# A change to a kernel

A Trainium2 kernel in raw Bass. Each change is traced through the code before it is run; then its result is given, and at the end why.

## The inputs

From the reference program:

~~~python
kernel_name = 'mk_gnn_ffn_d1_gnn_r8_bf09d8'
~~~

The reference program's inputs, by name, type and shape:

~~~text
x: float32 [6250, 256]
src: int32 [100000]
dst: int32 [100000]
L0_gnn_W: float32 [256, 256]
L0_gnn_att_src: float32 [8, 32]
L0_gnn_att_dst: float32 [8, 32]
L0_gnn_bias: float32 [256]
L0_gnn_ln_scale: float32 [256]
L0_gnn_ln_bias: float32 [256]
L0_ffn_gate_w: float32 [256, 8]
L0_ffn_gate_b: float32 [8]
L0_ffn_w1: float32 [8, 256, 1024]
L0_ffn_b1: float32 [8, 1024]
L0_ffn_w2: float32 [8, 1024, 256]
L0_ffn_b2: float32 [8, 256]
~~~

## The kernel

This version passes the check below. Parts that the changes do not touch are left out, as marked.

~~~python
from contextlib import ExitStack
import concourse.bass as bass
from concourse import mybir
P = 128
F32 = mybir.dt.float32
I32 = mybir.dt.int32
ACT = mybir.ActivationFunctionType
ALU = mybir.AluOpType
AX_X = mybir.AxisListType.X
HEADS, HC = 8, 32
GC = HC + 1
SUB = 2
STEP = SUB * P
UN = 4
NJ = SUB * UN
NA = 4
PH = 4
PAD_NODE = 9999
BIG = 1.0e30
SLOPE = 0.2
EPS = 1e-5
FAR = 1 << 20
FMAX = 3.4028234663852886e38
def wait_for(eng, sem, count):
    if isinstance(count, int) and count <= 0:
        return
    eng.wait_ge(sem, count)
def own(eng, carrier):
    eng.sem_inc(carrier, 1)
# ... lines 30 to 47 left out
def build(nc, x, ed, dstp, W, att_s, att_d, bias, ln_s, ln_b, gate_w, gate_b, w1, b1, w2, b2, out):
    N, D = x.shape
    E = ed.shape[0] - 2 * STEP
    NB = -(-N // P)
    TAIL = N - (NB - 1) * P
    ROW = HEADS * GC
    NX = gate_w.shape[1]
    F = w1.shape[2]
    CAP = -(-5 * N // (4 * NX))
    SL = -(-CAP // P) * P
    NSTEP = (E + NB * (STEP - 1)) // STEP
    NBATCH = -(-NSTEP // UN)
    TS = 4 * P
    assert NBATCH * UN <= TS and D == HEADS * HC
    EC = dstp.shape[1]
    KD = D // P
    FC = F // P
    table = nc.dram_tensor("table", [NB * P, ROW], F32).ap()
    sched_e = nc.dram_tensor("sched_e", [P, TS // P], I32).ap()
    sched_b = nc.dram_tensor("sched_b", [P, TS // P], I32).ap()
    sched_f = nc.dram_tensor("sched_f", [P, TS // P], F32).ap()
    xbuf = nc.dram_tensor("xbuf", [NX * SL, D], F32).ap()
    ybuf = nc.dram_tensor("ybuf", [NX * SL, D], F32).ap()
    with ExitStack() as ctx:
        def sb(name, shape, dt=F32):
            return ctx.enter_context(nc.sbuf_tensor(name, shape, dt))
        def sem(name):
            return ctx.enter_context(nc.semaphore(name))
        bank = [ctx.enter_context(nc.psum_tensor(f"bank{i}", [P, 512], F32)) for i in range(8)]
        x_sb = sb("x_sb", [P, NB, D])
        acc = sb("acc", [P, NB * ROW])
        G = sb("G", [P, PH, NJ * ROW])
        oh = sb("oh", [P, 2, NJ, P])
        ohT = sb("ohT", [P, 2, NJ, P])
        adst = sb("adst", [P, NB * HEADS])
        mv = sb("mv", [P, NB, 2])
        rstd = sb("rstd", [P, NB])
        ident = sb("ident", [P, P])
        iota_n = sb("iota_n", [P, P])
        ones = sb("ones", [P, P])
        is_last_p = sb("is_last_p", [P, 1])
# ... lines 89 to 94 left out
        with ExitStack() as c1:
            def sb1(name, shape, dt=F32):
                return c1.enter_context(nc.sbuf_tensor(name, shape, dt))
            def sem1(name):
                return ctx.enter_context(nc.semaphore(name))
# ... lines 100 to 313 left out
        with ExitStack() as c2:
            def sb2(name, shape, dt=F32):
                return c2.enter_context(nc.sbuf_tensor(name, shape, dt))
            def sem2(name):
                return ctx.enter_context(nc.semaphore(name))
            H1 = UN + 1
            ei = sb2("ei", [P, PH, NJ, 4], I32)
            nl = sb2("nl", [P, NJ, 2])
            drel = sb2("drel", [P, 2, NJ])
            dist = sb2("dist", [P, NA, P])
            mk = sb2("mk", [P, 2, NJ * HEADS])
            scm = sb2("scm", [P, 2, NJ * HEADS])
            mT = sb2("mT", [NJ * HEADS, P])
            fm = sb2("fm", [NJ * HEADS, P])
            lm = sb2("lm", [P, NJ, HEADS + 1])
            t8 = sb2("t8", [P, NJ])
            cand = sb2("cand", [P, NJ, HEADS])
            cm = sb2("cm", [P, UN, HEADS])
            zb = sb2("zb", [P, UN, HEADS])
            zc = sb2("zc", [P, HEADS, H1])
            blk = sb2("blk", [P, TS])
            mk5 = sb2("mk5", [P, HEADS, H1])
            dm = sb2("dm", [P, 2, 2 * HEADS, H1])
            mold = sb2("mold", [P, HEADS, UN])
            dfm = sb2("dfm", [P, 2, HEADS, UN])
            so = sb2("so", [P, 2, HEADS, UN])
# ... lines 340 to 344 left out
            scaled = sb2("scaled", [P, ROW])
            s_ei = [sem2(f"s_ei{r}") for r in range(PH)]
            s_g = [sem2(f"s_g{r}") for r in range(PH)]
            a_sc, a_mk, a_oh, a_so, a_ex, a_d, a_dist, a_one, a_acc = (
                sem2("a_" + n) for n in "sc mk oh so ex d dist one acc".split())
            p_tr, p_oh, p_fm, p_nm, p_de, p_agg = (sem2("p_" + n) for n in "tr oh fm nm de agg".split())
            d_tab, d_pre, d_drel, d_mk, d_oh, d_scan, d_lm, d_mk5, d_c, d_al, d_msg, d_sc, d_acc = (
                sem2("d_" + n) for n in "tab pre drel mk oh scan lm mk5 c al msg sc acc".split())
            N_C, N_AL = 9, 4
            bTR, bOH, bNM, bDE, bAG = bank[0], bank[1:3], bank[3], bank[4], bank[5:7]
            def G4(r):
                return G[:, r, :].rearrange("p (j h g) -> p j h g", j=NJ, g=GC)
            block = c2.enter_context(nc.Block())
            def schedule_regs(eng, tab, regs, t, top):
                eng.load(regs, tab[0:1, bass.ds(t * UN, UN)])
                return [eng.snap(q, min_val=0, max_val=top) for q in regs]
            @block.sync
            def _(sp):
                regs = [sp.alloc_register(f"sp_e{u}") for u in range(UN)]
                def load_edges(t, r, n):
                    e0 = schedule_regs(sp, etab, regs, t, E)
                    wait_for(sp, s_g[r], 16 * NJ * n)
                    own(sp, gate_sp)
                    wait_for(sp, d_drel, t - PH + 1)
                    own(sp, gate_sp)
                    for u in range(UN):
                        sp.dma_start(ei[:, r, u * SUB:(u + 1) * SUB, :].rearrange("p s c -> p (s c)"),
                                     ed[bass.ds(e0[u], STEP), :].rearrange("(p s) c -> p (s c)", s=SUB)).then_inc(s_ei[r], 16)
                slots(sp, NBATCH, PH, [(0, load_edges)])
            @block.gpsimd
            def _(pool):
                def gather(t, r, n):
                    pool.wait_ge(s_ei[r], 16 * UN * (n + 1))
                    own(pool, gate)
                    if not (isinstance(t, int) and t < PH):
                        pool.wait_ge(p_agg, UN * (t - PH + 1))
                        own(pool, gate)
                    for j in range(NJ):
                        pool.indirect_dma_start(G[:, r, j * ROW:(j + 1) * ROW], None, table,
                                                bass.IndirectOffsetOnAxis(ei[:, r, j, 0:1], 0)).then_inc(s_g[r], 16)
                slots(pool, NBATCH, PH, [(0, gather)])
            @block.scalar
            def _(act):
                regs_d = [act.alloc_register(f"act_d{u}") for u in range(UN)]
                regs_a = [act.alloc_register(f"act_a{u}") for u in range(UN)]
                def scale_old(t, r, n):
                    act.wait_ge(d_c, N_C * (t + 1))
                    wait_for(act, d_sc, UN * (t - 1))
                    act.activation(so[:, r % 2], dfm[:, r % 2], ACT.Exp).then_inc(a_so, 1)
                def take_asrc(t, r, n):
                    act.wait_ge(s_g[r], 16 * NJ * (n + 1))
                    wait_for(act, d_al, N_AL * (t - 1))
                    act.copy(scm[:, r % 2].rearrange("p (j h) -> p j h", h=HEADS), G4(r)[:, :, :, HC]).then_inc(a_sc, 1)
                def exps(t, r, n):
                    act.wait_ge(d_al, N_AL * (t + 1))
                    act.activation(G4(r)[:, :, :, HC], a4[:, :, :], ACT.Exp).then_inc(a_ex, 1)
                def copy_mask(t, r, n):
                    act.wait_ge(p_tr, t + 1)
                    wait_for(act, d_scan, t)
                    act.copy(mT[:, :], bTR[0:NJ * HEADS, P:2 * P]).then_inc(a_mk, 1)
                def copy_oht(half):
                    def f(t, r, n):
                        act.wait_ge(p_oh, 2 * t + half + 1)
                        if half == 0:
                            wait_for(act, p_de, t - 1)
                        act.copy(ohT[:, r % 2, half * 4:half * 4 + 4, :].rearrange("p j e -> p (j e)"),
                                 bOH[half][:, :]).then_inc(a_oh, 1)
                    return f
                def take_adst(t, r, n):
                    b = schedule_regs(act, btab, regs_d, t, NB - 1)
                    wait_for(act, p_de, t - 1)
                    for u in range(UN):
                        o = act.copy(dm[:, r % 2, 0:HEADS, u + 1], adst[:, bass.ds(b[u] * HEADS, HEADS)])
                    o.then_inc(a_d, 1)
                def one_hots(t, r, n):
                    act.wait_ge(d_drel, t + 1)
                    wait_for(act, a_one, t)
                    for i in range(NA):
                        o = act.activation(dist[:, i, :], iota_n[:, :], ACT.Abs, scale=-1.0,
                                           bias=drel[:, r % 2, NJ - NA + i:NJ - NA + i + 1])
                    o.then_inc(a_dist, 1)
                def one_hots_out(t, r, n):
                    act.wait_ge(a_dist, t + 1)
                    wait_for(act, p_agg, UN * (t - 1))
                    act.activation(oh[:, r % 2, NJ - NA:NJ, :], dist[:, :, :], ACT.Relu, scale=-1.0, bias=1.0).then_inc(a_one, 1)
                def keep(us):
                    def f(t, r, n):
                        b = schedule_regs(act, btab, regs_a, t, NB - 1)
                        for u in us:
                            act.wait_ge(d_acc, UN * t + u + 1)
                            wait_for(act, a_acc, UN * t + u)
                            own(act, gate_act)
                            act.copy(acc[:, bass.ds(b[u] * ROW, ROW)], cur[:, u % 2, :]).then_inc(a_acc, 1)
                    return f
                slots(act, NBATCH, PH, [(1, scale_old), (0, take_asrc), (0, one_hots), (0, one_hots_out), (1, exps), (2, keep([2, 3])),
                                        (0, copy_mask), (0, take_adst), (0, copy_oht(0)), (0, copy_oht(1)),
                                        (1, keep([0, 1]))])
            @block.tensor
            def _(pe):
                def spread(t, r, n):
                    pe.wait_ge(a_oh, 2 * t + 2)
                    pe.wait_ge(d_c, N_C * t + 7)
                    pe.wait_ge(a_d, t + 1)
                    wait_for(pe, d_al, N_AL * t)
                    for j in range(NJ):
                        mm = pe.matmul(bDE[:, j * 16:j * 16 + 16], ohT[:, r % 2, j, :], dm[:, r % 2, :, j // SUB + 1],
                                       start=True, stop=True)
                    mm.then_inc(p_de, 1)
                def turn(t, r, n):
                    wait_for(pe, d_lm, t)
                    pe.wait_ge(a_sc, t + 1)
                    pe.wait_ge(d_mk, t + 1)
                    own(pe, gate_pe)
                    pe.transpose(bTR[0:NJ * HEADS, 0:P], scm[:, r % 2], ident[:, :])
                    pe.transpose(bTR[0:NJ * HEADS, P:2 * P], mk[:, r % 2], ident[:, :]).then_inc(p_tr, 1)
                def turn_oh(half):
                    def f(t, r, n):
                        if half == 0:
                            pe.wait_ge(d_oh, t + 1)
                        else:
                            pe.wait_ge(a_one, t + 1)
                        wait_for(pe, a_oh, 2 * (t - 1) + half + 1)
                        for j in range(4):
                            mm = pe.transpose(bOH[half][:, j * P:(j + 1) * P], oh[:, r % 2, half * 4 + j, :], ident[:, :])
                        mm.then_inc(p_oh, 1)
                    return f
                def turn_max(t, r, n):
                    pe.wait_ge(d_scan, t + 1)
                    own(pe, gate_pe)
                    pe.transpose(bTR[:, 2 * P:2 * P + NJ * HEADS], fm[:, :], ident[0:NJ * HEADS, 0:NJ * HEADS]).then_inc(p_fm, 1)
                def node_max(t, r, n):
                    pe.wait_ge(d_lm, t + 1)
                    pe.wait_ge(d_oh, t + 1)
                    pe.wait_ge(a_one, t + 1)
                    wait_for(pe, d_c, N_C * t)
                    for j in range(NJ):
                        mm = pe.matmul(bNM[:, j * 9:j * 9 + 9], oh[:, r % 2, j, :], lm[:, j, :], start=True, stop=True)
                    mm.then_inc(p_nm, 1)
                def total(u):
                    def f(t, r, n):
                        pe.wait_ge(d_msg, UN * t + u + 1)
                        wait_for(pe, d_acc, UN * t + u - 1)
                        for s in range(SUB):
                            j = u * SUB + s
                            mm = pe.matmul(bAG[u % 2][:, 0:ROW], oh[:, r % 2, j, :], G[:, r, j * ROW:(j + 1) * ROW],
                                           start=(s == 0), stop=(s == SUB - 1))
                        mm.then_inc(p_agg, 1)
                    return f
                slots(pe, NBATCH, PH, [(1, spread), (0, turn), (1, total(0)), (0, turn_max), (0, turn_oh(0)), (1, total(1)),
                                       (0, node_max), (0, turn_oh(1)), (1, total(2)), (1, total(3))])
            @block.vector
            def _(dve):
                dve.memset(cur[:, :, :], 0.0).then_inc(d_tab, 1)
                dve.memset(dm[:, 1, :, :], -BIG).then_inc(d_tab, 1)
                dve.memset(mk5[:, :, 0], -BIG).then_inc(d_tab, 1)
                dve.memset(blk[:, 0:1], 1.0).then_inc(d_tab, 1)
                dve.tensor_tensor(blk[:, 1:TS], bbase[:, 1:TS], bbase[:, 0:TS - 1], ALU.not_equal).then_inc(d_tab, 1)
                dve.wait_ge(d_tab, 5)
                dve.tensor_scalar(blk[:, :], blk[:, :], -BIG, None, ALU.mult).then_inc(d_tab, 1)
                dve.wait_ge(d_tab, 6)
                def edge_marks(t, r, n):
                    e = ei[:, r]
                    dve.wait_ge(s_ei[r], 16 * UN * (n + 1))
# ... lines 508 to 510 left out
                    dve.tensor_tensor(drel[:, r % 2, :].rearrange("p (u s) -> p u s", s=SUB),
                                      e[:, :, 2].rearrange("p (u s) -> p u s", s=SUB),
                                      bbase[:, bass.ds(t * UN, UN)].unsqueeze(2).to_broadcast([P, UN, SUB]),
                                      ALU.subtract).then_inc(d_drel, 1)
                    dve.tensor_copy(mk5[:, :, 1:H1], blk[:, bass.ds(t * UN, UN)].unsqueeze(1).to_broadcast([P, HEADS, UN])).then_inc(d_mk5, 1)
                    wait_for(dve, p_tr, t - 1)
                    dve.wait_ge(d_pre, 2 * t + 1)
                    dve.tensor_scalar(mk[:, r % 2].rearrange("p (j h) -> p j h", h=HEADS),
                                      nl[:, :, 0].unsqueeze(2).to_broadcast([P, NJ, HEADS]), -BIG, None, ALU.mult).then_inc(d_mk, 1)
                    wait_for(dve, p_nm, t)
                    dve.tensor_scalar(lm[:, :, HEADS], nl[:, :, 1], is_last_p[:, 0:1], None, ALU.max).then_inc(d_pre, 1)
                def one_hots(t, r, n):
                    dve.wait_ge(d_drel, t + 1)
                    wait_for(dve, p_agg, UN * (t - 1))
                    for j in range(NJ - NA):
                        o = dve.tensor_scalar(oh[:, r % 2, j, :], iota_n[:, :], drel[:, r % 2, j:j + 1], None, ALU.is_equal)
                    o.then_inc(d_oh, 1)
                def alphas(t, r, n):
                    de = bDE[:, 0:NJ * 16].rearrange("p (j c) -> p j c", c=16)
                    dve.wait_ge(p_de, t + 1)
                    dve.tensor_tensor(a1[:, :, :], scm[:, r % 2].rearrange("p (j h) -> p j h", h=HEADS),
                                      de[:, :, 0:HEADS], ALU.add).then_inc(d_al, 1)
                    dve.wait_ge(d_al, N_AL * t + 1)
                    dve.scalar_tensor_tensor(a2[:, :, :], a1[:, :, :], SLOPE, a1[:, :, :], ALU.mult, ALU.max).then_inc(d_al, 1)
                    dve.wait_ge(d_al, N_AL * t + 2)
                    dve.tensor_tensor(a3[:, :, :], a2[:, :, :], de[:, :, HEADS:16], ALU.subtract).then_inc(d_al, 1)
                    dve.wait_ge(d_al, N_AL * t + 3)
                    wait_for(dve, a_ex, t)
                    dve.tensor_scalar(a4[:, :, :], a3[:, :, :], 0.0, None, ALU.min).then_inc(d_al, 1)
                def scan(t, r, n):
                    dve.wait_ge(a_mk, t + 1)
                    wait_for(dve, p_fm, t)
                    dve.tensor_tensor_scan(fm[:, :], mT[:, :], bTR[0:NJ * HEADS, 0:P], -BIG, ALU.add, ALU.max).then_inc(d_scan, 1)
                def last_max(t, r, n):
                    dve.wait_ge(p_fm, t + 1)
                    dve.wait_ge(d_pre, 2 * (t + 1))
                    dve.tensor_tensor(lm[:, :, 0:HEADS],
                                      bTR[:, 2 * P:2 * P + NJ * HEADS].rearrange("p (j h) -> p j h", h=HEADS),
                                      lm[:, :, HEADS].unsqueeze(2).to_broadcast([P, NJ, HEADS]), ALU.mult).then_inc(d_lm, 1)
                nm = bNM[:, 0:NJ * 9].rearrange("p (j c) -> p j c", c=9)
                def presence(t, r, n):
                    dve.wait_ge(p_nm, t + 1)
                    dve.tensor_scalar(t8[:, :], nm[:, :, HEADS], BIG, -BIG, ALU.mult, ALU.add).then_inc(d_c, 1)
                    wait_for(dve, d_c, N_C * t)
                    dve.tensor_copy(zc[:, :, 0], dm[:, (r + 1) % 2, HEADS:, UN]).then_inc(d_c, 1)
                def candidates(t, r, n):
                    dve.wait_ge(d_c, N_C * t + 2)
                    dve.tensor_tensor(cand[:, :, :], nm[:, :, 0:HEADS], t8[:, :].unsqueeze(2).to_broadcast([P, NJ, HEADS]),
                                      ALU.add).then_inc(d_c, 1)
                def of_superstep(t, r, n):
                    dve.wait_ge(d_c, N_C * t + 3)
                    cs = cand[:, :, :].rearrange("p (u s) h -> p u s h", s=SUB)
                    dve.tensor_tensor(cm[:, :, :], cs[:, :, 0, :], cs[:, :, 1, :], ALU.max).then_inc(d_c, 1)
                def with_adst(t, r, n):
                    dve.wait_ge(d_c, N_C * t + 4)
                    dve.wait_ge(a_d, t + 1)
                    dve.tensor_tensor(zb[:, :, :], cm[:, :, :], dm[:, r % 2, 0:HEADS, 1:H1].rearrange("p h u -> p u h"),
                                      ALU.add).then_inc(d_c, 1)
                def leaky(t, r, n):
                    dve.wait_ge(d_c, N_C * t + 5)
                    dve.scalar_tensor_tensor(zc[:, :, 1:H1].rearrange("p h u -> p u h"), zb[:, :, :], SLOPE, zb[:, :, :],
                                             ALU.mult, ALU.max).then_inc(d_c, 1)
                def running(t, r, n):
                    dve.wait_ge(d_c, N_C * t + 6)
                    dve.wait_ge(d_mk5, t + 1)
                    wait_for(dve, p_de, t - 1)
                    dve.tensor_tensor_scan(dm[:, r % 2, HEADS:, :].rearrange("p h u -> p (h u)"),
                                           mk5[:, :, :].rearrange("p h u -> p (h u)"),
                                           zc[:, :, :].rearrange("p h u -> p (h u)"), -BIG, ALU.add, ALU.max).then_inc(d_c, 1)
                def before(t, r, n):
                    dve.wait_ge(d_c, N_C * t + 7)
                    dve.tensor_tensor(mold[:, :, :], dm[:, r % 2, HEADS:, 0:UN], mk5[:, :, 1:H1], ALU.add).then_inc(d_c, 1)
                def change(t, r, n):
                    dve.wait_ge(d_c, N_C * t + 8)
                    wait_for(dve, a_so, t - 1)
                    dve.tensor_tensor(dfm[:, r % 2], mold[:, :, :], dm[:, r % 2, HEADS:, 1:H1], ALU.subtract).then_inc(d_c, 1)
                def weigh(u):
                    def f(t, r, n):
                        if u == 0:
                            dve.wait_ge(a_ex, t + 1)
                        g = G4(r)[:, u * SUB:(u + 1) * SUB].rearrange("p s h g -> p (s h) g")
                        dve.tensor_tensor(g[:, :, 0:HC], g[:, :, 0:HC], g[:, :, HC:GC].to_broadcast([P, SUB * HEADS, HC]),
                                          ALU.mult).then_inc(d_msg, 1)
                    return f
                def rescale(u):
                    def f(t, r, n):
                        if u == 0:
                            dve.wait_ge(a_so, t + 1)
                        wait_for(dve, d_acc, UN * t + u)
                        dve.tensor_tensor(scaled[:, :].rearrange("p (h g) -> p h g", g=GC),
                                          cur[:, (u + 1) % 2, :].rearrange("p (h g) -> p h g", g=GC),
                                          so[:, r % 2, :, u:u + 1].to_broadcast([P, HEADS, GC]), ALU.mult).then_inc(d_sc, 1)
                    return f
                def add_new(u):
                    def f(t, r, n):
                        dve.wait_ge(d_sc, UN * t + u + 1)
                        dve.wait_ge(p_agg, UN * t + u + 1)
                        wait_for(dve, a_acc, UN * t + u - 1)
                        dve.tensor_tensor(cur[:, u % 2, :], scaled[:, :], bAG[u % 2][:, 0:ROW], ALU.add).then_inc(d_acc, 1)
                    return f
                slots(dve, NBATCH, PH, [
                    (2, rescale(2)), (1, alphas), (2, add_new(2)), (0, edge_marks), (0, one_hots),
                    (2, rescale(3)), (1, weigh(0)), (2, add_new(3)), (1, weigh(1)), (0, scan), (1, rescale(0)), (1, weigh(2)),
                    (0, last_max), (1, weigh(3)), (1, add_new(0)), (0, presence), (1, rescale(1)), (0, candidates),
                    (0, of_superstep), (1, add_new(1)), (0, with_adst), (0, leaky), (0, running), (0, before), (0, change)])
        rw = sb("rw", [P, NB])
        gidx = sb("gidx", [P, NB], I32)
        with ExitStack() as c3:
            def sb3(name, shape, dt=F32):
                return c3.enter_context(nc.sbuf_tensor(name, shape, dt))
            def sem3(name):
                return ctx.enter_context(nc.semaphore(name))
# ... lines 623 to 637 left out
            NE = NB * NX
# ... lines 639 to 665 left out
            def _(sp):
                for i, a in enumerate((bias, ln_s, ln_b)):
                    sp.dma_start(biasT[:, i, :], a.rearrange("(o d) -> o d", o=1).to_broadcast([P, D])).then_inc(s_par, 16)
                sp.dma_start(gw[:, :, :], gate_w.rearrange("(k p) e -> p k e", p=P)).then_inc(s_par, 16)
                sp.dma_start(gb[:, :], gate_b.rearrange("(o d) -> o d", o=1).to_broadcast([P, NX])).then_inc(s_par, 16)
# ... lines 671 to 857 left out
        with ExitStack() as c4:
            def sem4(name):
                return ctx.enter_context(nc.semaphore(name))
            CH = SL // 2
            MT = CH // P
            NI = 2 * NX
# ... lines 864 to 873 left out
            b1s = c4.enter_context(nc.sbuf_tensor("b1s", [P, NX * FC], F32))
            b2s = c4.enter_context(nc.sbuf_tensor("b2s", [P, NX * D], F32))
# ... lines 876 to 882 left out
            def _(sp):
                sp.dma_start(b1s[:, :], b1).then_inc(s_b, 16)
                sp.dma_start(b2s[:, :], b2.rearrange("(o e) d -> o (e d)", o=1).to_broadcast([P, NX * D])).then_inc(s_b, 16)
                def load(t, r, n):
                    wait_for(sp, m_t, t - 3)
                    sp.dma_start(xe[r].rearrange("p (m d) -> p m d", m=MT),
                                 xbuf[bass.ds(t * CH, CH), :].rearrange("(m p) d -> p m d", p=P)).then_inc(s_xe[r], 16)
                    if r % 2 == 0:
                        e = 2 * n + r // 2
                        wait_for(sp, m_y, MT * (t - 2))
                        sp.dma_start(w1s[r // 2], w1[bass.ds(e, 1)].rearrange("o (k p) f -> p (o k) f", p=P)).then_inc(s_wt[r // 2], 16)
                        sp.dma_start(w2s[r // 2], w2[bass.ds(e, 1)].rearrange("o (c p) d -> p (o c) d", p=P)).then_inc(s_wt[r // 2], 16)
                slots(sp, NI, 4, [(0, load)])
            @block.gpsimd
            def _(pool):
                def store(t, r, n):
                    pool.wait_ge(m_yo, MT * (t + 1))
                    own(pool, gate)
                    pool.dma_start(ybuf[bass.ds(t * CH, CH), :].rearrange("(m p) d -> p m d", p=P), yo[r % 2]).then_inc(s_yo[r % 2], 16)
                slots(pool, NI, 4, [(0, store)])
                for i in range(2):
                    pool.wait_ge(s_yo[i], 16 * (NI // 2))
# ... lines 905 to 935 left out
            def _(act):
                act.wait_ge(s_b, 32)
                def relu(t, r, n):
                    wait_for(act, m_y, MT * (t - 1))
                    for c in range(FC):
                        act.wait_ge(m_h, FC * t + c + 1)
                        e = 2 * n + r // 2
                        own(act, gate_act)
                        act.activation(h1[r % 2][:, c, :], bank[2 + c % 4][:, 0:CH], ACT.Relu,
                                       bias=b1s[:, bass.ds(e * FC + c, 1)]).then_inc(m_relu, 1)
                slots(act, NI, 4, [(0, relu)])
# ... lines 947 to 966 left out
        with ExitStack() as c5:
            def sem5(name):
                return ctx.enter_context(nc.semaphore(name))
            NG = 4
# ... lines 971 to 982 left out
            def _(pool):
                for t in range(NB):
                    i = t % NG
                    if t >= NG:
                        pool.wait_ge(k_w, t - NG + 1)
                    pool.indirect_dma_start(yg[i], None, ybuf, bass.IndirectOffsetOnAxis(gidx[:, t:t + 1], 0)).then_inc(s_yg[i], 16)
            @block.scalar
            def _(act):
                def weigh_y(t, r, n):
                    act.wait_ge(s_yg[r], 16 * (n + 1))
                    wait_for(act, k_o, t - NG + 1)
                    own(act, gate_act)
                    act.activation(yw[r], yg[r], ACT.Copy, scale=rw[:, bass.ds(t, 1)]).then_inc(k_w, 1)
                slots(act, NB, NG, [(0, weigh_y)])
# ... lines 997 to 1015 left out
                def total(t, r, n):
                    dve.wait_ge(k_q, t + 1)
                    wait_for(dve, s_res[r], 16 * n)
                    dve.tensor_tensor(res[r], yw[r], tile(x_sb, t), ALU.add).then_inc(k_o, 1)
                slots(dve, NB, NG, [(0, masks), (1, replace), (2, replace_nan), (3, total)])
            @block.sync
            def _(sp):
                def store(t, r, n):
                    sp.wait_ge(k_o, t + 1)
                    sp.dma_start(out[bass.ds(t * P, P), :], res[r]).then_inc(s_res[r], 16)
                slots(sp, NB - 1, NG, [(0, store)])
                sp.wait_ge(k_o, NB)
                sp.dma_start(out[(NB - 1) * P:N, :], res[(NB - 1) % NG][0:TAIL, :]).then_inc(s_res[(NB - 1) % NG], 16)
                for i in range(NG):
                    sp.wait_ge(s_res[i], 16 * len(range(i, NB, NG)))
def kernel(**inputs):
# ... lines 1032 to 1049 left out
    aps = {k: nc.dram_tensor("in_" + k, a.shape, mybir.dt.from_np(a.dtype), kind="ExternalInput").ap() for k, a in arrays.items()}
    o = nc.dram_tensor("out", [arrays["x"].shape[0], arrays["x"].shape[1]], F32, kind="ExternalOutput").ap()
# ... lines 1052 to 1055 left out
~~~

## The check

Each version is built for the chip and then run in the instruction-level simulator with its race detector on. The run must end, and the outputs must be finite and agree with the reference within bounds. A version can fail by a data race, a semaphore race, a deadlock, NaN or inf, wrong values, a read of memory that it has not written, or a refusal by the build. The simulator fills memory that was never written with NaN and refuses most reads of bytes that still belong to an earlier tile.

## Change 1, to the kernel above

~~~diff
--- before.py
+++ after.py
@@ -4,16 +4,19 @@
 P = 128
 F32 = mybir.dt.float32
 I32 = mybir.dt.int32
+BF16 = mybir.dt.bfloat16
 ACT = mybir.ActivationFunctionType
 ALU = mybir.AluOpType
 AX_X = mybir.AxisListType.X
 HEADS, HC = 8, 32
 GC = HC + 1
-SUB = 2
+SUB = 4
 STEP = SUB * P
-UN = 4
+UN = 2
 NJ = SUB * UN
 NA = 4
+NQ = 4
+PW = NJ // NQ
 PH = 4
 PAD_NODE = 9999
 BIG = 1.0e30
@@ -316,16 +319,23 @@
                 return c2.enter_context(nc.sbuf_tensor(name, shape, dt))
             def sem2(name):
                 return ctx.enter_context(nc.semaphore(name))
+            ohTb, ohb = (ohT[:, i].rearrange("p j e -> p (j e)").bitcast(BF16).rearrange("p (r j e) -> p r j e", r=2, j=NJ)
+                         for i in range(2))
             H1 = UN + 1
             ei = sb2("ei", [P, PH, NJ, 4], I32)
             nl = sb2("nl", [P, NJ, 2])
             drel = sb2("drel", [P, 2, NJ])
             dist = sb2("dist", [P, NA, P])
             mk = sb2("mk", [P, 2, NJ * HEADS])
-            scm = sb2("scm", [P, 2, NJ * HEADS])
+            scm = sb2("scm", [P, PH, NJ * HEADS])
             mT = sb2("mT", [NJ * HEADS, P])
             fm = sb2("fm", [NJ * HEADS, P])
-            lm = sb2("lm", [P, NJ, HEADS + 1])
+            lm = sb2("lm", [P, NJ, HEADS])
+            lmr = sb2("lmr", [P, NJ, HEADS])
+            lmb = sb2("lmb", [P, 3, NJ, HEADS + 1], BF16)
+            identb = sb2("identb", [P, P], BF16)
+            adr = sb2("adr", [P, NB * HEADS])
+            adb = sb2("adb", [P, 3, NB * HEADS], BF16)
             t8 = sb2("t8", [P, NJ])
             cand = sb2("cand", [P, NJ, HEADS])
             cm = sb2("cm", [P, UN, HEADS])
@@ -333,7 +343,10 @@
             zc = sb2("zc", [P, HEADS, H1])
             blk = sb2("blk", [P, TS])
             mk5 = sb2("mk5", [P, HEADS, H1])
-            dm = sb2("dm", [P, 2, 2 * HEADS, H1])
+            adu = sb2("adu", [P, 2, UN, HEADS])
+            mx = sb2("mx", [P, 2, HEADS, H1])
+            mxr = sb2("mxr", [P, UN, HEADS])
+            dmb = sb2("dmb", [P, 2, 3, UN, 2 * HEADS], BF16)
             mold = sb2("mold", [P, HEADS, UN])
             dfm = sb2("dfm", [P, 2, HEADS, UN])
             so = sb2("so", [P, 2, HEADS, UN])
@@ -345,13 +358,14 @@
             scaled = sb2("scaled", [P, ROW])
             s_ei = [sem2(f"s_ei{r}") for r in range(PH)]
             s_g = [sem2(f"s_g{r}") for r in range(PH)]
-            a_sc, a_mk, a_oh, a_so, a_ex, a_d, a_dist, a_one, a_acc = (
-                sem2("a_" + n) for n in "sc mk oh so ex d dist one acc".split())
+            a_sc, a_mk, a_oh, a_so, a_ex, a_d, a_dist, a_one, a_f32, a_acc = (
+                sem2("a_" + n) for n in "sc mk oh so ex d dist one f32 acc".split())
             p_tr, p_oh, p_fm, p_nm, p_de, p_agg = (sem2("p_" + n) for n in "tr oh fm nm de agg".split())
-            d_tab, d_pre, d_drel, d_mk, d_oh, d_scan, d_lm, d_mk5, d_c, d_al, d_msg, d_sc, d_acc = (
-                sem2("d_" + n) for n in "tab pre drel mk oh scan lm mk5 c al msg sc acc".split())
-            N_C, N_AL = 9, 4
+            d_tab, d_pre, d_drel, d_mk, d_oh, d_scan, d_lm, d_mk5, d_c, d_mp, d_al, d_msg, d_sc, d_acc = (
+                sem2("d_" + n) for n in "tab pre drel mk oh scan lm mk5 c mp al msg sc acc".split())
+            N_C, N_AL, N_LM, N_MP = 9, 4, 5, 4
             bTR, bOH, bNM, bDE, bAG = bank[0], bank[1:3], bank[3], bank[4], bank[5:7]
+            bOHb = [bOH[i][:, 0:NJ // 2 * P // 2].bitcast(BF16) for i in range(2)]
             def G4(r):
                 return G[:, r, :].rearrange("p (j h g) -> p j h g", j=NJ, g=GC)
             block = c2.enter_context(nc.Block())
@@ -377,7 +391,7 @@
                     pool.wait_ge(s_ei[r], 16 * UN * (n + 1))
                     own(pool, gate)
                     if not (isinstance(t, int) and t < PH):
-                        pool.wait_ge(p_agg, UN * (t - PH + 1))
+                        pool.wait_ge(p_agg, NQ * (t - PH + 1))
                         own(pool, gate)
                     for j in range(NJ):
                         pool.indirect_dma_start(G[:, r, j * ROW:(j + 1) * ROW], None, table,
@@ -393,8 +407,8 @@
                     act.activation(so[:, r % 2], dfm[:, r % 2], ACT.Exp).then_inc(a_so, 1)
                 def take_asrc(t, r, n):
                     act.wait_ge(s_g[r], 16 * NJ * (n + 1))
-                    wait_for(act, d_al, N_AL * (t - 1))
-                    act.copy(scm[:, r % 2].rearrange("p (j h) -> p j h", h=HEADS), G4(r)[:, :, :, HC]).then_inc(a_sc, 1)
+                    wait_for(act, d_al, N_AL * (t - PH + 1))
+                    act.copy(scm[:, r].rearrange("p (j h) -> p j h", h=HEADS), G4(r)[:, :, :, HC]).then_inc(a_sc, 1)
                 def exps(t, r, n):
                     act.wait_ge(d_al, N_AL * (t + 1))
                     act.activation(G4(r)[:, :, :, HC], a4[:, :, :], ACT.Exp).then_inc(a_ex, 1)
@@ -407,14 +421,15 @@
                         act.wait_ge(p_oh, 2 * t + half + 1)
                         if half == 0:
                             wait_for(act, p_de, t - 1)
-                        act.copy(ohT[:, r % 2, half * 4:half * 4 + 4, :].rearrange("p j e -> p (j e)"),
-                                 bOH[half][:, :]).then_inc(a_oh, 1)
+                        act.copy(ohTb[:, r % 2, half * 4:half * 4 + 4, :].rearrange("p j e -> p (j e)"),
+                                 bOHb[half]).then_inc(a_oh, 1)
                     return f
                 def take_adst(t, r, n):
                     b = schedule_regs(act, btab, regs_d, t, NB - 1)
                     wait_for(act, p_de, t - 1)
                     for u in range(UN):
-                        o = act.copy(dm[:, r % 2, 0:HEADS, u + 1], adst[:, bass.ds(b[u] * HEADS, HEADS)])
+                        act.copy(adu[:, r % 2, u, :], adst[:, bass.ds(b[u] * HEADS, HEADS)])
+                        o = act.copy(dmb[:, r % 2, :, u, 0:HEADS], adb[:, :, bass.ds(b[u] * HEADS, HEADS)])
                     o.then_inc(a_d, 1)
                 def one_hots(t, r, n):
                     act.wait_ge(d_drel, t + 1)
@@ -425,8 +440,14 @@
                     o.then_inc(a_dist, 1)
                 def one_hots_out(t, r, n):
                     act.wait_ge(a_dist, t + 1)
-                    wait_for(act, p_agg, UN * (t - 1))
-                    act.activation(oh[:, r % 2, NJ - NA:NJ, :], dist[:, :, :], ACT.Relu, scale=-1.0, bias=1.0).then_inc(a_one, 1)
+                    wait_for(act, p_nm, t - 1)
+                    wait_for(act, a_f32, t - 1)
+                    act.activation(ohb[:, r % 2, NJ - NA:NJ, :], dist[:, :, :], ACT.Relu, scale=-1.0, bias=1.0).then_inc(a_one, 1)
+                def one_hots_f32(t, r, n):
+                    act.wait_ge(d_oh, t + 1)
+                    act.wait_ge(a_one, t + 1)
+                    wait_for(act, p_agg, NQ * (t - 1))
+                    act.copy(oh[:, r % 2], ohb[:, r % 2]).then_inc(a_f32, 1)
                 def keep(us):
                     def f(t, r, n):
                         b = schedule_regs(act, btab, regs_a, t, NB - 1)
@@ -436,26 +457,29 @@
                             own(act, gate_act)
                             act.copy(acc[:, bass.ds(b[u] * ROW, ROW)], cur[:, u % 2, :]).then_inc(a_acc, 1)
                     return f
-                slots(act, NBATCH, PH, [(1, scale_old), (0, take_asrc), (0, one_hots), (0, one_hots_out), (1, exps), (2, keep([2, 3])),
-                                        (0, copy_mask), (0, take_adst), (0, copy_oht(0)), (0, copy_oht(1)),
-                                        (1, keep([0, 1]))])
+                act.wait_ge(d_tab, 12)
+                slots(act, NBATCH, PH, [
+                    (3, keep([1])), (2, scale_old), (0, take_asrc), (2, exps), (0, one_hots), (0, copy_mask), (0, one_hots_out),
+                    (1, one_hots_f32), (0, copy_oht(0)), (0, copy_oht(1)), (0, take_adst), (2, keep([0]))])
             @block.tensor
             def _(pe):
+                pe.wait_ge(d_tab, 12)
                 def spread(t, r, n):
                     pe.wait_ge(a_oh, 2 * t + 2)
-                    pe.wait_ge(d_c, N_C * t + 7)
+                    pe.wait_ge(d_mp, N_MP * (t + 1))
                     pe.wait_ge(a_d, t + 1)
                     wait_for(pe, d_al, N_AL * t)
                     for j in range(NJ):
-                        mm = pe.matmul(bDE[:, j * 16:j * 16 + 16], ohT[:, r % 2, j, :], dm[:, r % 2, :, j // SUB + 1],
-                                       start=True, stop=True)
+                        for i in range(3):
+                            mm = pe.matmul(bDE[:, j * 16:j * 16 + 16], ohTb[:, r % 2, j, :], dmb[:, r % 2, i, j // SUB, :],
+                                           start=(i == 0), stop=(i == 2))
                     mm.then_inc(p_de, 1)
                 def turn(t, r, n):
-                    wait_for(pe, d_lm, t)
+                    wait_for(pe, d_lm, N_LM * (t - 1) + 1)
                     pe.wait_ge(a_sc, t + 1)
                     pe.wait_ge(d_mk, t + 1)
                     own(pe, gate_pe)
-                    pe.transpose(bTR[0:NJ * HEADS, 0:P], scm[:, r % 2], ident[:, :])
+                    pe.transpose(bTR[0:NJ * HEADS, 0:P], scm[:, r], ident[:, :])
                     pe.transpose(bTR[0:NJ * HEADS, P:2 * P], mk[:, r % 2], ident[:, :]).then_inc(p_tr, 1)
                 def turn_oh(half):
                     def f(t, r, n):
@@ -465,7 +489,7 @@
                             pe.wait_ge(a_one, t + 1)
                         wait_for(pe, a_oh, 2 * (t - 1) + half + 1)
                         for j in range(4):
-                            mm = pe.transpose(bOH[half][:, j * P:(j + 1) * P], oh[:, r % 2, half * 4 + j, :], ident[:, :])
+                            mm = pe.transpose(bOHb[half][:, j * P:(j + 1) * P], ohb[:, r % 2, half * 4 + j, :], identb[:, :])
                         mm.then_inc(p_oh, 1)
                     return f
                 def turn_max(t, r, n):
@@ -473,35 +497,49 @@
                     own(pe, gate_pe)
                     pe.transpose(bTR[:, 2 * P:2 * P + NJ * HEADS], fm[:, :], ident[0:NJ * HEADS, 0:NJ * HEADS]).then_inc(p_fm, 1)
                 def node_max(t, r, n):
-                    pe.wait_ge(d_lm, t + 1)
+                    pe.wait_ge(d_lm, N_LM * (t + 1))
                     pe.wait_ge(d_oh, t + 1)
                     pe.wait_ge(a_one, t + 1)
                     wait_for(pe, d_c, N_C * t)
                     for j in range(NJ):
-                        mm = pe.matmul(bNM[:, j * 9:j * 9 + 9], oh[:, r % 2, j, :], lm[:, j, :], start=True, stop=True)
+                        for i in range(3):
+                            mm = pe.matmul(bNM[:, j * 9:j * 9 + 9], ohb[:, r % 2, j, :], lmb[:, i, j, :], start=(i == 0), stop=(i == 2))
                     mm.then_inc(p_nm, 1)
-                def total(u):
+                def total(q):
+                    u, s0 = q * PW // SUB, q * PW % SUB
                     def f(t, r, n):
-                        pe.wait_ge(d_msg, UN * t + u + 1)
-                        wait_for(pe, d_acc, UN * t + u - 1)
-                        for s in range(SUB):
+                        if q == 0:
+                            pe.wait_ge(a_f32, t + 1)
+                        pe.wait_ge(d_msg, NQ * t + q + 1)
+                        if s0 == 0:
+                            wait_for(pe, d_acc, UN * t + u - 1)
+                        for s in range(s0, s0 + PW):
                             j = u * SUB + s
                             mm = pe.matmul(bAG[u % 2][:, 0:ROW], oh[:, r % 2, j, :], G[:, r, j * ROW:(j + 1) * ROW],
                                            start=(s == 0), stop=(s == SUB - 1))
                         mm.then_inc(p_agg, 1)
                     return f
-                slots(pe, NBATCH, PH, [(1, spread), (0, turn), (1, total(0)), (0, turn_max), (0, turn_oh(0)), (1, total(1)),
-                                       (0, node_max), (0, turn_oh(1)), (1, total(2)), (1, total(3))])
+                slots(pe, NBATCH, PH, [
+                    (0, turn), (2, total(0)), (0, turn_oh(0)), (2, total(1)), (0, turn_oh(1)), (1, spread), (2, total(2)),
+                    (0, turn_max), (2, total(3)), (0, node_max)])
             @block.vector
             def _(dve):
                 dve.memset(cur[:, :, :], 0.0).then_inc(d_tab, 1)
-                dve.memset(dm[:, 1, :, :], -BIG).then_inc(d_tab, 1)
+                dve.memset(mx[:, 1, :, :], -BIG).then_inc(d_tab, 1)
                 dve.memset(mk5[:, :, 0], -BIG).then_inc(d_tab, 1)
                 dve.memset(blk[:, 0:1], 1.0).then_inc(d_tab, 1)
+                dve.memset(lmb[:, :, :, :], 0.0).then_inc(d_tab, 1)
+                dve.tensor_copy(identb[:, :], ident[:, :]).then_inc(d_tab, 1)
+                dve.tensor_copy(adb[:, 0, :], adst[:, :]).then_inc(d_tab, 1)
                 dve.tensor_tensor(blk[:, 1:TS], bbase[:, 1:TS], bbase[:, 0:TS - 1], ALU.not_equal).then_inc(d_tab, 1)
-                dve.wait_ge(d_tab, 5)
+                dve.wait_ge(d_tab, 8)
                 dve.tensor_scalar(blk[:, :], blk[:, :], -BIG, None, ALU.mult).then_inc(d_tab, 1)
-                dve.wait_ge(d_tab, 6)
+                dve.tensor_tensor(adr[:, :], adst[:, :], adb[:, 0, :], ALU.subtract).then_inc(d_tab, 1)
+                dve.wait_ge(d_tab, 10)
+                dve.tensor_copy(adb[:, 1, :], adr[:, :]).then_inc(d_tab, 1)
+                dve.wait_ge(d_tab, 11)
+                dve.tensor_tensor(adb[:, 2, :], adr[:, :], adb[:, 1, :], ALU.subtract).then_inc(d_tab, 1)
+                dve.wait_ge(d_tab, 12)
                 def edge_marks(t, r, n):
                     e = ei[:, r]
                     dve.wait_ge(s_ei[r], 16 * UN * (n + 1))
@@ -512,28 +550,35 @@
                                       e[:, :, 2].rearrange("p (u s) -> p u s", s=SUB),
                                       bbase[:, bass.ds(t * UN, UN)].unsqueeze(2).to_broadcast([P, UN, SUB]),
                                       ALU.subtract).then_inc(d_drel, 1)
-                    dve.tensor_copy(mk5[:, :, 1:H1], blk[:, bass.ds(t * UN, UN)].unsqueeze(1).to_broadcast([P, HEADS, UN])).then_inc(d_mk5, 1)
+                def scan_marks(t, r, n):
                     wait_for(dve, p_tr, t - 1)
                     dve.wait_ge(d_pre, 2 * t + 1)
                     dve.tensor_scalar(mk[:, r % 2].rearrange("p (j h) -> p j h", h=HEADS),
                                       nl[:, :, 0].unsqueeze(2).to_broadcast([P, NJ, HEADS]), -BIG, None, ALU.mult).then_inc(d_mk, 1)
                     wait_for(dve, p_nm, t)
-                    dve.tensor_scalar(lm[:, :, HEADS], nl[:, :, 1], is_last_p[:, 0:1], None, ALU.max).then_inc(d_pre, 1)
-                def one_hots(t, r, n):
-                    dve.wait_ge(d_drel, t + 1)
-                    wait_for(dve, p_agg, UN * (t - 1))
-                    for j in range(NJ - NA):
-                        o = dve.tensor_scalar(oh[:, r % 2, j, :], iota_n[:, :], drel[:, r % 2, j:j + 1], None, ALU.is_equal)
-                    o.then_inc(d_oh, 1)
-                def alphas(t, r, n):
-                    de = bDE[:, 0:NJ * 16].rearrange("p (j c) -> p j c", c=16)
+                    dve.tensor_scalar(lmb[:, 0, :, HEADS], nl[:, :, 1], is_last_p[:, 0:1], None, ALU.max).then_inc(d_pre, 1)
+                def one_hot(j):
+                    def f(t, r, n):
+                        if j == 0:
+                            dve.wait_ge(d_drel, t + 1)
+                            wait_for(dve, p_nm, t - 1)
+                            wait_for(dve, a_f32, t - 1)
+                        o = dve.tensor_scalar(ohb[:, r % 2, j, :], iota_n[:, :], drel[:, r % 2, j:j + 1], None, ALU.is_equal)
+                        if j == NJ - NA - 1:
+                            o.then_inc(d_oh, 1)
+                    return f
+                de = bDE[:, 0:NJ * 16].rearrange("p (j c) -> p j c", c=16)
+                def with_dst(t, r, n):
                     dve.wait_ge(p_de, t + 1)
-                    dve.tensor_tensor(a1[:, :, :], scm[:, r % 2].rearrange("p (j h) -> p j h", h=HEADS),
+                    dve.tensor_tensor(a1[:, :, :], scm[:, r].rearrange("p (j h) -> p j h", h=HEADS),
                                       de[:, :, 0:HEADS], ALU.add).then_inc(d_al, 1)
+                def alpha(t, r, n):
                     dve.wait_ge(d_al, N_AL * t + 1)
                     dve.scalar_tensor_tensor(a2[:, :, :], a1[:, :, :], SLOPE, a1[:, :, :], ALU.mult, ALU.max).then_inc(d_al, 1)
+                def less_max(t, r, n):
                     dve.wait_ge(d_al, N_AL * t + 2)
                     dve.tensor_tensor(a3[:, :, :], a2[:, :, :], de[:, :, HEADS:16], ALU.subtract).then_inc(d_al, 1)
+                def bounded(t, r, n):
                     dve.wait_ge(d_al, N_AL * t + 3)
                     wait_for(dve, a_ex, t)
                     dve.tensor_scalar(a4[:, :, :], a3[:, :, :], 0.0, None, ALU.min).then_inc(d_al, 1)
@@ -544,27 +589,59 @@
                 def last_max(t, r, n):
                     dve.wait_ge(p_fm, t + 1)
                     dve.wait_ge(d_pre, 2 * (t + 1))
-                    dve.tensor_tensor(lm[:, :, 0:HEADS],
+                    dve.tensor_tensor(lm[:, :, :],
                                       bTR[:, 2 * P:2 * P + NJ * HEADS].rearrange("p (j h) -> p j h", h=HEADS),
-                                      lm[:, :, HEADS].unsqueeze(2).to_broadcast([P, NJ, HEADS]), ALU.mult).then_inc(d_lm, 1)
+                                      lmb[:, 0, :, HEADS].unsqueeze(2).to_broadcast([P, NJ, HEADS]), ALU.mult).then_inc(d_lm, 1)
+                def last_max_part(i):
+                    def f(t, r, n):
+                        dve.wait_ge(d_lm, N_LM * t + 1 + i)
+                        if i == 0:
+                            o = dve.tensor_copy(lmb[:, 0, :, 0:HEADS], lm[:, :, :])
+                        elif i == 1:
+                            o = dve.tensor_tensor(lmr[:, :, :], lm[:, :, :], lmb[:, 0, :, 0:HEADS], ALU.subtract)
+                        elif i == 2:
+                            o = dve.tensor_copy(lmb[:, 1, :, 0:HEADS], lmr[:, :, :])
+                        else:
+                            o = dve.tensor_tensor(lmb[:, 2, :, 0:HEADS], lmr[:, :, :], lmb[:, 1, :, 0:HEADS], ALU.subtract)
+                        o.then_inc(d_lm, 1)
+                    return f
+                def node_max_part(i):
+                    def f(t, r, n):
+                        m = mx[:, r % 2, :, 1:H1].rearrange("p h u -> p u h")
+                        hi, mid, lo = (dmb[:, r % 2, k, :, HEADS:2 * HEADS] for k in range(3))
+                        if i == 0:
+                            dve.wait_ge(d_c, N_C * t + 7)
+                            wait_for(dve, p_de, t - 1)
+                            o = dve.tensor_copy(hi, m)
+                        else:
+                            dve.wait_ge(d_mp, N_MP * t + i)
+                        if i == 1:
+                            o = dve.tensor_tensor(mxr[:, :, :], m, hi, ALU.subtract)
+                        elif i == 2:
+                            o = dve.tensor_copy(mid, mxr[:, :, :])
+                        elif i == 3:
+                            o = dve.tensor_tensor(lo, mxr[:, :, :], mid, ALU.subtract)
+                        o.then_inc(d_mp, 1)
+                    return f
                 nm = bNM[:, 0:NJ * 9].rearrange("p (j c) -> p j c", c=9)
                 def presence(t, r, n):
                     dve.wait_ge(p_nm, t + 1)
                     dve.tensor_scalar(t8[:, :], nm[:, :, HEADS], BIG, -BIG, ALU.mult, ALU.add).then_inc(d_c, 1)
                     wait_for(dve, d_c, N_C * t)
-                    dve.tensor_copy(zc[:, :, 0], dm[:, (r + 1) % 2, HEADS:, UN]).then_inc(d_c, 1)
+                    dve.tensor_copy(zc[:, :, 0], mx[:, (r + 1) % 2, :, UN]).then_inc(d_c, 1)
+                    wait_for(dve, d_c, N_C * t)
+                    dve.tensor_copy(mk5[:, :, 1:H1], blk[:, bass.ds(t * UN, UN)].unsqueeze(1).to_broadcast([P, HEADS, UN])).then_inc(d_mk5, 1)
                 def candidates(t, r, n):
                     dve.wait_ge(d_c, N_C * t + 2)
                     dve.tensor_tensor(cand[:, :, :], nm[:, :, 0:HEADS], t8[:, :].unsqueeze(2).to_broadcast([P, NJ, HEADS]),
                                       ALU.add).then_inc(d_c, 1)
                 def of_superstep(t, r, n):
                     dve.wait_ge(d_c, N_C * t + 3)
-                    cs = cand[:, :, :].rearrange("p (u s) h -> p u s h", s=SUB)
-                    dve.tensor_tensor(cm[:, :, :], cs[:, :, 0, :], cs[:, :, 1, :], ALU.max).then_inc(d_c, 1)
+                    dve.tensor_reduce(cm[:, :, :], cand[:, :, :].rearrange("p (u s) h -> p u h s", s=SUB), AX_X, ALU.max).then_inc(d_c, 1)
                 def with_adst(t, r, n):
                     dve.wait_ge(d_c, N_C * t + 4)
                     dve.wait_ge(a_d, t + 1)
-                    dve.tensor_tensor(zb[:, :, :], cm[:, :, :], dm[:, r % 2, 0:HEADS, 1:H1].rearrange("p h u -> p u h"),
+                    dve.tensor_tensor(zb[:, :, :], cm[:, :, :], adu[:, r % 2],
                                       ALU.add).then_inc(d_c, 1)
                 def leaky(t, r, n):
                     dve.wait_ge(d_c, N_C * t + 5)
@@ -573,23 +650,22 @@
                 def running(t, r, n):
                     dve.wait_ge(d_c, N_C * t + 6)
                     dve.wait_ge(d_mk5, t + 1)
-                    wait_for(dve, p_de, t - 1)
-                    dve.tensor_tensor_scan(dm[:, r % 2, HEADS:, :].rearrange("p h u -> p (h u)"),
+                    dve.tensor_tensor_scan(mx[:, r % 2, :, :].rearrange("p h u -> p (h u)"),
                                            mk5[:, :, :].rearrange("p h u -> p (h u)"),
                                            zc[:, :, :].rearrange("p h u -> p (h u)"), -BIG, ALU.add, ALU.max).then_inc(d_c, 1)
                 def before(t, r, n):
                     dve.wait_ge(d_c, N_C * t + 7)
-                    dve.tensor_tensor(mold[:, :, :], dm[:, r % 2, HEADS:, 0:UN], mk5[:, :, 1:H1], ALU.add).then_inc(d_c, 1)
+                    dve.tensor_tensor(mold[:, :, :], mx[:, r % 2, :, 0:UN], mk5[:, :, 1:H1], ALU.add).then_inc(d_c, 1)
                 def change(t, r, n):
                     dve.wait_ge(d_c, N_C * t + 8)
                     wait_for(dve, a_so, t - 1)
-                    dve.tensor_tensor(dfm[:, r % 2], mold[:, :, :], dm[:, r % 2, HEADS:, 1:H1], ALU.subtract).then_inc(d_c, 1)
-                def weigh(u):
+                    dve.tensor_tensor(dfm[:, r % 2], mold[:, :, :], mx[:, r % 2, :, 1:H1], ALU.subtract).then_inc(d_c, 1)
+                def weigh(q):
                     def f(t, r, n):
-                        if u == 0:
+                        if q == 0:
                             dve.wait_ge(a_ex, t + 1)
-                        g = G4(r)[:, u * SUB:(u + 1) * SUB].rearrange("p s h g -> p (s h) g")
-                        dve.tensor_tensor(g[:, :, 0:HC], g[:, :, 0:HC], g[:, :, HC:GC].to_broadcast([P, SUB * HEADS, HC]),
+                        g = G4(r)[:, q * PW:(q + 1) * PW].rearrange("p s h g -> p (s h) g")
+                        dve.tensor_tensor(g[:, :, 0:HC], g[:, :, 0:HC], g[:, :, HC:GC].to_broadcast([P, PW * HEADS, HC]),
                                           ALU.mult).then_inc(d_msg, 1)
                     return f
                 def rescale(u):
@@ -604,15 +680,17 @@
                 def add_new(u):
                     def f(t, r, n):
                         dve.wait_ge(d_sc, UN * t + u + 1)
-                        dve.wait_ge(p_agg, UN * t + u + 1)
+                        dve.wait_ge(p_agg, NQ * t + (u + 1) * NQ // UN)
                         wait_for(dve, a_acc, UN * t + u - 1)
                         dve.tensor_tensor(cur[:, u % 2, :], scaled[:, :], bAG[u % 2][:, 0:ROW], ALU.add).then_inc(d_acc, 1)
                     return f
                 slots(dve, NBATCH, PH, [
-                    (2, rescale(2)), (1, alphas), (2, add_new(2)), (0, edge_marks), (0, one_hots),
-                    (2, rescale(3)), (1, weigh(0)), (2, add_new(3)), (1, weigh(1)), (0, scan), (1, rescale(0)), (1, weigh(2)),
-                    (0, last_max), (1, weigh(3)), (1, add_new(0)), (0, presence), (1, rescale(1)), (0, candidates),
-                    (0, of_superstep), (1, add_new(1)), (0, with_adst), (0, leaky), (0, running), (0, before), (0, change)])
+                    (0, edge_marks), (2, with_dst), (0, scan_marks), (2, alpha), (1, presence), (2, less_max), (3, rescale(1)),
+                    (2, bounded), (1, candidates), (0, one_hot(0)), (1, of_superstep), (0, one_hot(1)), (1, with_adst),
+                    (0, one_hot(2)), (1, leaky), (0, one_hot(3)), (1, running), (2, weigh(0)), (1, before), (1, node_max_part(0)),
+                    (3, add_new(1)), (1, change), (1, node_max_part(1)), (2, weigh(1)), (1, node_max_part(2)), (0, scan),
+                    (1, node_max_part(3)), (2, rescale(0)), (2, weigh(2)), (0, last_max), (2, weigh(3)), (0, last_max_part(0)),
+                    (2, add_new(0)), (0, last_max_part(1)), (0, last_max_part(2)), (0, last_max_part(3))])
         rw = sb("rw", [P, NB])
         gidx = sb("gidx", [P, NB], I32)
         with ExitStack() as c3:
~~~

### Trace

1. The diff, in order.
- Constants: `SUB` 4, `UN` 2, so `STEP` 512, `NJ` 8, `H1` 3, `NQ` 4, `PW` 2. BF16 is added.
- `ohTb` and `ohb` are bf16 views of the two halves of `ohT`. `scm` gets `PH` slots. New: `lmr`, `lmb`, `identb`, `adr`, `adb`. `dm` is split into `adu`, `mx`, `dmb`, with `mxr`.
- New semaphores `a_f32` and `d_mp`. `N_LM` = 5, `N_MP` = 4. `bOHb` is a bf16 view of banks 1 and 2.
- Pool: the `p_agg` wait uses `NQ`.
- Scalar: `take_asrc`, `copy_oht`, `take_adst` and `one_hots_out` are changed, `one_hots_f32` is new, and the slot list is reordered with `keep([1])` first and `keep([0])` last.
- Tensor: three bf16 matmuls per product, bf16 transposes, four `total(q)`, and a new order.
- Vector: a setup of 12 increments, then `scan_marks`, `one_hot(j)`, split alphas, `last_max_part`, `node_max_part`, `mk5` moved into `presence`, and a new order.

2. Views. `ohT[:, i]` holds 8*128 = 1024 fp32 = 2048 bf16, which is 2*8*128. It fits `r=2, j=NJ`. `bOHb[half]` is 4*128/2 = 256 fp32 words = 512 bf16, so four 128-column transposes fill it. The Trainium skill's PSUM page says that a transpose writes its input dtype, and that 2-byte elements land correctly at unit step with even aligned runs; these runs are of 128. Each view stays in one bank. A bf16 read by ScalarE is allowed there.

3. Setup count. Seven increments precede the `not_equal` one, making 8; `wait_ge(d_tab, 8)` matches. Then 10, 11, 12. `adb[:, 0]`, `adr`, `adb[:, 1]` and `adb[:, 2]` are each written before their read, and PE and ACT wait for 12. `identb` is written by then too. This closes.

4. Does the split of `last_max` keep order? `last_max(t)` takes `d_lm` to 5t+1, and part i waits 5t+1+i, ending at 5t+5. `node_max` waits 5(t+1). For t=0: 1, 2, 3, 4, 5. `lmb` of trip t-1 is released by `wait_for(dve, p_nm, t)` in `scan_marks`. Columns `HEADS` of parts 1 and 2 stay 0 from the memset. `turn(t)` waits 5(t-1)+1, which covers the read of `bTR` by `last_max(t-1)`.

5. Is the `dmb` split complete before `spread`? Parts take `d_mp` 4t to 4t+4 and `spread` waits `N_MP * (t + 1)`. At t=2 part 0 waits `p_de` 1, the reader of slot 0 at t=0. Three bf16 parts hold the 24-bit mantissa. `presence(0)` reads `mx[:, 1, :, UN]`, which the memset wrote. `mk5` is rewritten only after `d_c` reaches 9t, beyond its readers at 7 and 8 of t-1.

6. Are the one-hot buffers guarded? `ohb[t % 2]` waits `p_nm` t-1 and `a_f32` t-1; PE order puts `turn_oh(1)(t-2)` before `node_max(t-2)`, and matmuls complete in program order by the skill. `oh` in fp32 waits `p_agg` 4(t-1). `total(0)` waits `a_f32` t+1. `scm[:, r]` waits `d_al` 4(t-3), past its reader at t-4. Nothing opens here.

7. Does `p_agg` agree? `total(q)` increments once, so 4 per trip. `add_new(0)` waits 4t+2 and `add_new(1)` 4t+4. The gather waits 4(t-3). The counts match.

8. Now the slot orders across engines. `slots` is left out; the printed lags, arguments and lists read as "in round T run each entry with t = T - lag, in list order". Take the scalar list for round 3:
- `(3, keep([1]))`, t=0: `act.wait_ge(d_acc, UN * t + u + 1)` is `d_acc >= 2`.
- then `scale_old(1)`, `take_asrc(3)`, `exps(1)`, and so on.

The increments of `d_acc` come only from `add_new`: `add_new(0)(0)` gives 1 and `add_new(1)(0)` gives 2.

9. Where is `add_new(1)(0)` on the vector queue? Its lag is 3, so it is in round 3 as well. Before it in that list stand `edge_marks(3)`, `with_dst(1)`, ..., `bounded(1)`, ..., `running(2)`, and `weigh(0)` with lag 2, that is t=1. `weigh(0)(1)` does `dve.wait_ge(a_ex, t + 1)`, so `a_ex >= 2`.

10. Can `a_ex` be 2 before then? `exps` has lag 2 on ACT: `exps(0)` is in round 2 and gives 1. `exps(1)` is in round 3, fourth, behind `keep([1])(0)`. So ACT at `keep([1])(0)` waits for `add_new(1)(0)`; DVE cannot issue it before `weigh(0)(1)`, which waits for `exps(1)`, which ACT cannot issue before `keep([1])(0)`. The skill gives each engine its own in-order instruction stream, with ScalarE and VectorE queues strict FIFO, so neither engine steps past its wait.

11. Is the cycle an artefact of the count? In the old lists ACT ran `(1, exps)` before `(2, keep([2, 3]))`, while DVE ran `weigh(0)` before `add_new(3)`; that order had no loop. Here `keep` stands ahead of `exps`. In a general round T the need is `d_acc >= 2(T-3)+2` against `a_ex >= T-1`, the same cycle, so it does not depend on timing. Only a different reading of `slots` (sorting by lag) would remove it, and the deliberately interleaved lists speak against that.

12. Do rounds 0 to 2 run? `keep([1])` has t<0 there. In round 2 `weigh(0)(0)` needs `a_ex` 1; `exps(0)` follows `scale_old(0)`, whose `d_c` 9 comes from `change(0)` in DVE round 1, and `take_asrc(2)`, whose gather has a free slot. `with_dst(0)` needs `spread(0)`, in PE round 1. These proceed, so round 3 is reached.

13. Space: `adr` and `adb` grow with `NB`; many allocations are not printed, so no total can be formed. The omitted `edge_marks` lines hold the `nl` write and any wait before the `drel` write; they are not judged.

14. Weighing. Data guards, counts and bf16 operands that could be traced close. The ACT/DVE cycle in round 3 is certain on every schedule under the printed order and comes before any output is written. The forecast is a hang: ACT stopped at `d_acc >= 2`, DVE at `a_ex >= 2`, with PE and Pool then starving. The remaining doubt is the unseen `slots` and the uncounted space.

Verdict before the run: it deadlocks (chance of passing: 5 in 100).

### Result

The version deadlocked.

~~~text
DeadlockException: Deadlock detected!
simulate(): machine quiescent with 7 timeline(s) still parked — deadlock:
  Core 0: ACT waits for DVE, DVE waits for ACT.
  The program has branches, so an instruction said to be still to come may never run.
  Core 0: ACT is stuck at I-1243 (EventSemaphore, just before kernel.py:458): d_acc (Sem166) is 1 and must be >= 2. DVE I-3341 (TensorTensor, kernel.py:685) would add 1, but comes 5 instructions after I-3333, where DVE is stuck; 18 more instructions would add to it.
  Core 0: DVE is stuck at I-3333 (TensorTensor, kernel.py:668): a_ex (Sem141) is 1 and must be >= 2. ACT I-1256 (Activation, kernel.py:414) would add 1, but comes 5 instructions after I-1243, where ACT is stuck; 8 more instructions would add to it.
  Core 0: PE is stuck at I-2287 (EventSemaphore, just before kernel.py:482): a_sc (Sem137) is 3 and must be >= 4. ACT I-1254 (TensorCopy, kernel.py:411) would add 1, but comes 4 instructions after I-1243, where ACT is stuck; 6 more instructions would add to it.
  Core 0: PL is stuck at I-924 (EventSemaphore, just before kernel.py:397): p_agg (Sem152) is 4 and must be >= 8. PE I-2294 (Matmult, kernel.py:518) would add 1, but comes 5 instructions after I-2287, where PE is stuck; 35 more instructions would add to it.
  Core 0: SP is stuck at I-632 (EventSemaphore, just before kernel.py:385): d_drel (Sem155) is 4 and must be >= 5. DVE I-3391 (TensorTensor, kernel.py:549) would add 1, but comes 32 instructions after I-3333, where DVE is stuck; 5 more instructions would add to it.
~~~

## Trying a fix

Steps 8 to 10 found this: ACT I-1243 is `keep([1])` wanting `d_acc` 2, and DVE I-3333 is `weigh(0)` wanting `a_ex` 2. The entry `(3, keep([1]))` must follow `(2, exps)`; moving that entry alone keeps the vector order and every count.

~~~diff
--- before.py
+++ after.py
@@ -460,5 +460,5 @@
                 act.wait_ge(d_tab, 12)
                 slots(act, NBATCH, PH, [
-                    (3, keep([1])), (2, scale_old), (0, take_asrc), (2, exps), (0, one_hots), (0, copy_mask), (0, one_hots_out),
+                    (2, scale_old), (0, take_asrc), (2, exps), (3, keep([1])), (0, one_hots), (0, copy_mask), (0, one_hots_out),
                     (1, one_hots_f32), (0, copy_oht(0)), (0, copy_oht(1)), (0, take_adst), (2, keep([0]))])
             @block.tensor
~~~

In round T, `exps(T-2)` now needs only `bounded(T-2)`, ahead of `weigh(0)`; `add_new(1)(T-3)` follows and frees `keep([1])`, before `scan(T)` needs `copy_mask(T)`. Waits, counts and space stay; `a_acc` still rises in the order that `add_new` expects. The run stopped in round 3, so a later race or a wrong value in the bf16 splits may have been hidden, as may one in the unprinted drain. The traced guards make a pass likely. Chance of passing: 85 in 100.

The patched version passed the check.

The pass confirms that the wait cycle is gone and that no later fault shows in the simulator; the patched version was not run on a chip. The patch cures the fault and gives up the copy of `cur[:, 1]` ahead of `exps`. "must follow" is too strong: `(3, add_new(1))` ahead of `(2, weigh(0))` on DVE would also break the cycle. "needs only" is false: `exps` also stands behind `scale_old` and `take_asrc`.

## Why change 1 failed

The deciding rule is a skill page's: each engine has its own instruction stream, and the ScalarE and VectorE queues are strict FIFO. A wait at the head of one list therefore holds every later entry of it. Before the change, `(1, exps)` stood ahead of `(2, keep([2, 3]))`, so the scalar list had no such loop with `weigh(0)`. By that rule a chip would hang too (not run).

The trace in hindsight. The forecast was right, and steps 8 to 10 decided it. Steps 8 to 12 and the round order argued in the try rested on the left-out `slots`; the results bear out the reading that lists run in printed order with t = T - lag. Reaching round 3, argued in step 12, is confirmed: PE waiting for `a_sc` 4 in `turn` shows t=3 at lag 0. Space, open in step 13, is settled for the build, since this version ran. The omitted `edge_marks` lines and the data guards of steps 2 to 7 are not settled by the deadlock itself; the patched version keeps them unchanged and met no fault in the simulator.

To carry over. When per-engine slot lists with lags are reordered, write out a steady round for all the engines and follow each wait through the queues, across however many engines and rounds: no chain of waits may lead back to an entry that stands behind the wait it started from.
